# A change to a kernel

A Trainium2 kernel in raw Bass. Each change is traced through the code before it is run; then its result is given, and at the end why.

## The inputs

From the reference program:

~~~python
kernel_name = 'mk_xattn_ffn_d1_seqx_r4_3297f5'
~~~

The reference program's inputs, by name, type and shape:

~~~text
x: float32 [32, 256, 256]
ctx_1024: float32 [32, 77, 256]
L0_xattn_Wq: float32 [256, 256]
L0_xattn_bq: float32 [256]
L0_xattn_Wk: float32 [256, 256]
L0_xattn_bk: float32 [256]
L0_xattn_Wv: float32 [256, 256]
L0_xattn_bv: float32 [256]
L0_xattn_Wo: float32 [256, 256]
L0_xattn_bo: float32 [256]
L0_ffn_w1_w: float32 [1024, 256]
L0_ffn_w1_s: float32 [1024]
L0_ffn_w2_w: float32 [1024, 256]
L0_ffn_w2_s: float32 [1024]
L0_ffn_h1_w: float32 [1024, 1024]
L0_ffn_h1_s: float32 [1024]
L0_ffn_h2_w: float32 [1024, 1024]
L0_ffn_h2_s: float32 [1024]
L0_ffn_w3_w: float32 [256, 1024]
L0_ffn_w3_s: float32 [256]
~~~

## The kernel

This version passes the check below. Parts that the changes do not touch are left out, as marked.

~~~python
from contextlib import ExitStack
import concourse.bass as bass
from concourse import mybir
F32 = mybir.dt.float32
F32R = mybir.dt.float32r
I32 = mybir.dt.int32
ALU = mybir.AluOpType
ACT = mybir.ActivationFunctionType
AX_X = mybir.AxisListType.X
P = 128
B, TQ, TK, D = 32, 256, 77, 256
H = 8
HD = D // H
HID = 1024
TILE = 512
NB = TILE // TQ
NT = B // NB
NQ = TILE // P
KD = D // P
KH = HID // P
HG = H // 4
G2 = 2 * TK
def column_of(head):
    return 2 * (head % 4) + head // 4
SCALE = float(HD) ** -0.5
EPS = 1e-5
MASKED = -3.0e38
CHUNK = 2048
ORDER = [
    ("L1", 0), ("S", 0), ("L1", 1), ("MASK", 0), ("L1", 2), ("MAX", 0), ("S", 1), ("L1", 3), ("SUB", 0),
    ("L1", 4), ("L1", 5), ("L1", 6), ("L1", 7), ("L1E", 0),
    ("EXP", 0), ("MASK", 1), ("MAX", 1), ("SUB", 1), ("EXP", 1), ("SOFT", 0), ("L2", 0), ("SOFT", 1), ("L2", 1),
    ("L2", 2), ("PT", 0), ("PT", 1), ("L2", 3), ("PV", 0), ("PT", 2), ("L2", 4), ("PT", 3),
    ("L2", 5), ("PV", 1), ("L2", 6), ("O", 0), ("CTX", 0), ("L2", 7),
    ("L3", 0), ("LN2S", 0), ("L3", 1), ("L3", 2), ("LN2A", 0), ("LN1S", 0), ("L3", 3), ("L3", 4), ("ROWS", 0),
    ("L3", 5), ("LN1A", 0), ("L3", 6), ("T2", 0), ("L3", 7), ("K", 0), ("V", 0), ("Q", 0), ("L4", 0),
    ("L4", 1),
]
FFN = ("L1", "L1E", "L2", "L3", "L4")
NEXT = ("LN1S", "ROWS", "LN1A", "CTX", "K", "V", "Q")
def steps(f, a, b):
    if f is None:
        return FIRST
    tiles = [(s, n, f if s in FFN else b if s in NEXT else a) for s, n in ORDER]
    return [(s, n, t) for s, n, t in tiles if t is not None]
FIRST = [
    ("K", 0, 0), ("T1", 0, 0), ("V", 0, 0), ("LN1S", 0, 1), ("CHECK", 0, 0), ("Q", 0, 0), ("XLN", 0, 1),
    ("BIAS", 0, 0), ("S", 0, 0), ("MASK", 0, 0), ("MAX", 0, 0), ("CHECK", 1, 0), ("S", 1, 0), ("SUB", 0, 0),
    ("MASK", 1, 0), ("MAX", 1, 0), ("T1", 0, 1), ("EXP", 0, 0), ("SUB", 1, 0), ("CHECK", 2, 0), ("Q", 0, 1),
    ("SOFT", 0, 0), ("EXP", 1, 0), ("SOFT", 1, 0), ("SPIN", 8, 0), ("CHECK", 3, 0), ("PT", 0, 0), ("PT", 1, 0),
    ("PV", 0, 0), ("PT", 2, 0), ("PT", 3, 0), ("CHECK", 4, 0), ("PV", 1, 0), ("CTX", 0, 1), ("CHECK", 5, 0),
    ("O", 0, 0), ("SPIN", 4, 0), ("CHECK", 6, 0), ("LN2S", 0, 0), ("CHECK", 7, 0), ("BIAS", 0, 1), ("K", 0, 1), ("V", 0, 1),
    ("CHECK", 8, 0), ("LN2A", 0, 0), ("SPIN", 4, 0), ("CHECK", 9, 0), ("CHECK", 10, 0), ("T2", 0, 0), ("COUNT", 0, 0),
]
def build_kernel(nc, x, x_t, ctx_t, w_att, vectors, w1, w2, h1, h2, w3, out):
    x_tiles = x.rearrange("(t p j) d -> t p j d", j=NQ, p=P)
    out_tiles = out.rearrange("(t p j) d -> t p j d", j=NQ, p=P)
    ctx_tiles = ctx_t.rearrange("t p k c -> t p (k c)")
    with ExitStack() as es:
        def sem(name):
            return es.enter_context(nc.semaphore(name))
        slab_bytes = 211936
        es.enter_context(nc.sbuf_tensor("slab", [P, slab_bytes // 4], F32))
        base = nc.sbuf_base - slab_bytes
        top = [base]
        def put(name, shape, dt=F32, at=None):
            n = 4
            for s in shape[1:]:
                n *= s
            if at is None:
                at = top[0]
                top[0] += (n + 31) // 32 * 32
                assert top[0] <= base + slab_bytes, (name, top[0] - base)
            return nc.alloc_sbuf_tensor_at(name, shape, dt, offset=at), at
        w1_sb, w1_at = put("w1_sb", [P, KD, HID], F32R)
        w1_bits, _ = put("w1_bits", [P, KD, HID], at=w1_at)
        w2_sb, w2_at = put("w2_sb", [P, KD, HID], F32R)
        w2_bits, _ = put("w2_bits", [P, KD, HID], at=w2_at)
        h1_sb, h1_at = put("h1_sb", [P, KH, HID], F32R)
        h1_bits, _ = put("h1_bits", [P, KH, HID], at=h1_at)
        h2_sb, h2_at = put("h2_sb", [P, KH, HID], F32R)
        h2_bits, _ = put("h2_bits", [P, KH, HID], at=h2_at)
        w3_sb, w3_at = put("w3_sb", [P, KH, D], F32R)
        w3_bits, _ = put("w3_bits", [P, KH, D], at=w3_at)
        a_hi, a_hi_at = put("a_hi", [P, KH, TILE], F32R)
        a_lo, a_lo_at = put("a_lo", [P, KH, TILE], F32R)
        b_hi, b_hi_at = put("b_hi", [P, KH, TILE], F32R)
        b_lo, b_lo_at = put("b_lo", [P, KH, TILE], F32R)
        a_f32, _ = put("a_f32", [P, KH, TILE], at=a_lo_at)
        b_f32, _ = put("b_f32", [P, KH, TILE], at=b_lo_at)
        q_t, _ = put("q_t", [P, HG, TILE], at=b_lo_at + 4096)
        junk = [put(f"junk{i}", [P, CHUNK // 2], at=[a_hi_at, a_lo_at, b_hi_at][i // 4] + 4096 * (i % 4))[0] for i in range(11)]
        ln2_hi, ln2_at = put("ln2_hi", [P, KD, TILE], F32R)
        ln2_lo, _ = put("ln2_lo", [P, KD, TILE], F32R)
        attn_t, _ = put("attn_t", [TK, H, TQ], at=ln2_at)
        w_att_sb, _ = put("w_att_sb", [P, 4, KD, D])
        wq_sb, wk_sb, wv_sb, wo_sb = (w_att_sb[:, i] for i in range(4))
        x_in, _ = put("x_in", [P, NQ, D])
        xln, _ = put("xln", [P, NQ, D])
        ln1_t, _ = put("ln1_t", [P, KD, TILE])
        x1_keep, _ = put("x1_keep", [P, NQ, D])
        out_sb, out_at = put("out_sb", [P, NQ, D])
        ln1_rows, _ = put("ln1_rows", [P, 2, TILE], at=out_at)
        k_t, _ = put("k_t", [P, HG, NB * TK])
        v_sb, v_at = put("v_sb", [TK, NB, D])
        ctx_sb, _ = put("ctx_sb", [P, KD, NB * TK], at=v_at)
        probs, probs_at = put("probs", [P, NQ, H * TK])
        heads_t, _ = put("heads_t", [P, KD, TILE], at=probs_at)
        x1, _ = put("x1", [P, NQ, D], at=probs_at + 2 * H * TK * 4)
        ring = [put(f"ring{i}", [P, P])[0] for i in range(2)]
        id32, _ = put("id32", [P, P])
        mask, _ = put("mask", [P, TK])
        n_small = 4 * KH + 2 * KD
        vec, _ = put("vec", [P, n_small + 3 * D])
# ... lines 115 to 117 left out
        mx, _ = put("mx", [P, NQ, H])
        total, _ = put("total", [P, NQ, H])
        rtotal, _ = put("rtotal", [P, NQ, H])
# ... lines 121 to 123 left out
        rstd2 = put("rstd2", [P, NQ])[0][:]
        ln1_stat, _ = put("ln1_stat", [P, 2, NQ])
        spare, _ = put("spare", [P, 1])
        warm, _ = put("warm", [P, 1])
        eps, _ = put("eps", [P, NQ])
        minus_half, _ = put("minus_half", [P, NQ])
        inexact, _ = put("inexact", [P, 11])
        inexact_max, _ = put("inexact_max", [P, 1])
        inexact_row, _ = put("inexact_row", [P, 1])
        ones, _ = put("ones", [P, 1])
        flag, _ = put("flag", [1, 1], I32)
        rows_dram = nc.dram_tensor("ln1_rows_dram", (2, TILE), F32, kind="Internal").ap()
        fb = es.enter_context(nc.psum_tensor("ffn_banks", [P, 4, 512], F32))
        ab = es.enter_context(nc.psum_tensor("att_banks", [P, 4, 512], F32))
        x_loaded, x2_loaded, ctx_loaded, stored = sem("x_loaded"), sem("x2_loaded"), sem("ctx_loaded"), sem("stored")
        kv_w_loaded, q_w_loaded, o_w_loaded = sem("kv_w_loaded"), sem("q_w_loaded"), sem("o_w_loaded")
        vec_loaded, rows_vec_loaded = sem("vec_loaded"), sem("rows_vec_loaded")
        piece_loaded = [sem(f"piece_loaded{i}") for i in range(11)]
        ring_loaded = [sem("ring_loaded0"), sem("ring_loaded1")]
        ring_used = sem("ring_used")
        const_set, id_ready = sem("const_set"), sem("id_ready")
        dve_consts = sem("dve_consts")
        checked, max_checked, row_summed = sem("checked"), sem("max_checked"), sem("row_summed")
        w_kept, h1_kept, h2_kept, w3_kept = sem("w_kept"), sem("h1_kept"), sem("h2_kept"), sem("w3_kept")
        flag_summed, flag_ready = sem("flag_summed"), sem("flag_ready")
        ln_stats = [sem("ln1_stats"), sem("ln2_stats")]
        ln_mv = [sem("ln1_mv"), sem("ln2_mv")]
        ln_veps = [sem("ln1_veps"), sem("ln2_veps")]
        ln_rstd = [sem("ln1_rstd"), sem("ln2_rstd")]
        ln_ready = [sem("ln1_ready"), sem("ln2_ready")]
# ... lines 154 to 156 left out
        t1_ready, ln1t_done, k_ready, v_ready = sem("t1_ready"), sem("ln1t_done"), sem("k_ready"), sem("v_ready")
        k_done, v_done, q_ready, q_done = sem("k_done"), sem("v_done"), sem("q_ready"), sem("q_done")
# ... lines 159 to 163 left out
        x_biased, x1_done, x1_kept = sem("x_biased"), sem("x1_done"), sem("x1_kept")
# ... lines 165 to 169 left out
        l4_ready, out_scaled, out_ready = sem("l4_ready"), sem("out_scaled"), sem("out_ready")
        pieces = []
        for dram, bits, kept, cols, done in ((w1, w1_bits, w1_sb, HID, w_kept), (w2, w2_bits, w2_sb, HID, w_kept),
                                             (h1, h1_bits, h1_sb, HID, h1_kept), (h2, h2_bits, h2_sb, HID, h2_kept),
                                             (w3, w3_bits, w3_sb, D, w3_kept)):
# ... lines 175 to 179 left out
        NP = len(pieces)
        def low_halves(n):
            return pieces[n][1].bitcast(mybir.dt.uint16).rearrange("p (c two) -> p c two", two=2)[:, :, 0]
        def general_chunks(step, n):
            if step == "L1":
                return [w[:, k, n * P:(n + 1) * P] for w in (w1, w2) for k in range(KD)]
            if step in ("L2", "L3"):
                w = h1 if step == "L2" else h2
                return [w[:, k, n * P:(n + 1) * P] for k in range(KH)]
            if step == "L4":
                return [w3[:, k, c * P:(c + 1) * P] for _ in range(2) for c in range(KD) for k in range(KH)]
            return []
        CHUNKS = sum(len(general_chunks(s, n)) for s, n in ORDER if s in FFN)
        chunk_base = {}
        at = 0
# ... lines 195 to 198 left out
        block = es.enter_context(nc.Block())
        def whole_program(eng, one_pass):
            with eng.Fori(0, NT - 2) as f:
                one_pass(f, f + 1, f + 2)
            one_pass(NT - 2, NT - 1, None)
            one_pass(NT - 1, None, None)
        @block.sync
        def _(sp):
            def load_x(t):
                sp.dma_start(x_in[:], x_tiles[bass.ds(t, 1)].rearrange("a p j d -> (a p) j d")).then_inc(x_loaded, 16)
            def load_xt(t):
                sp.dma_start(ln1_t[:], x_t[bass.ds(t, 1)].rearrange("a p k q -> (a p) k q")).then_inc(xt_loaded, 16)
            def write_rows(t):
                sp.wait_ge(ln_rstd[0], 2 * t + 2)
                sp.dma_start(rows_dram.rearrange("s (p j) -> p s j", p=P), ln1_stat[:]).then_inc(rows_written, 16)
            def load_rows(t):
                sp.wait_ge(rows_written, 16 * (t + 1))
                src = rows_dram.rearrange("s q -> (s q)").unsqueeze(0).broadcast_to([P, 2 * TILE])
                sp.dma_start(ln1_rows[:].rearrange("p s q -> p (s q)"), src).then_inc(rows_loaded, 16)
            def load_ctx(t):
                src = ctx_tiles[t] if isinstance(t, int) else ctx_tiles[bass.ds(t, 1)].rearrange("a p c -> (a p) c")
                sp.dma_start(ctx_sb[:].rearrange("p k c -> p (k c)"), src).then_inc(ctx_loaded, 16)
            def load_piece(c):
                sp.dma_start(pieces[c][1], pieces[c][0]).then_inc(piece_loaded[c], 16)
            def keep_piece(c):
                sp.wait_ge(checked, c + 1)
                sp.dma_start(pieces[c][2].bitcast(F32), pieces[c][1]).then_inc(pieces[c][3], 16)
            def one_pass(f, a, b, general):
                for step, n, t in steps(f, a, b):
                    if step in FFN and general:
                        for i, src in enumerate(general_chunks(step, n)):
                            c = chunk_base[step, n] + i
                            sp.wait_ge(ring_used, CHUNKS * f + c + 1)
                            sp.dma_start(ring[c % 2][:], src).then_inc(ring_loaded[c % 2], 16)
                    if step == "CHECK":
                        keep_piece(n)
                    if step == "CTX":
                        sp.wait_ge(pv_ready, NB * t)
                        load_ctx(t)
                        if f is not None:
                            sp.wait_ge(x1_done, t)
                            load_x(t)
                            load_xt(t)
                    if step == "LN1S" and f is not None:
                        write_rows(t)
                    if step == "ROWS":
                        sp.wait_ge(stored, 16 * f + 16)
                        load_rows(t)
                    if step == "L4" and n == 1:
                        sp.wait_ge(out_ready, 2 * f + 4)
                        dst = out_tiles[f] if isinstance(f, int) else out_tiles[bass.ds(f, 1)].rearrange("a p j d -> (a p) j d")
                        sp.dma_start(dst, out_sb[:]).then_inc(stored, 16)
            sp.dma_start(x_in[:], x_tiles[0]).then_inc(x_loaded, 16)
            load_ctx(0)
            sp.dma_start(w_att_sb[:, 1:3], w_att[:, 1:3]).then_inc(kv_w_loaded, 16)
            sp.dma_start(vec[:, 0:n_small + D], vectors[:, 0:n_small + D]).then_inc(vec_loaded, 16)
            sp.dma_start(w_att_sb[:, 0], w_att[:, 0]).then_inc(q_w_loaded, 16)
            sp.dma_start(x1_keep[:], x_tiles[1]).then_inc(x2_loaded, 16)
            load_piece(0)
            load_piece(1)
            sp.dma_start(vec[:, n_small + D:], vectors[:, n_small + D:]).then_inc(rows_vec_loaded, 16)
            sp.dma_start(w_att_sb[:, 3], w_att[:, 3]).then_inc(o_w_loaded, 16)
            for c in range(2, NP):
                load_piece(c)
            one_pass(None, 0, 1, False)
            sp.wait_ge(flag_ready, 1)
            count = sp.value_load(flag[0:1, 0:1], min_val=0, max_val=1 << 23)
            with sp.If(count < 1):
                whole_program(sp, lambda f, a, b: one_pass(f, a, b, False))
            with sp.Else():
                whole_program(sp, lambda f, a, b: one_pass(f, a, b, True))
            sp.wait_ge(stored, 16 * (NT + 1))
        @block.tensor
        def _(pe):
            def product(psum, w_sb, rows, hi, lo, ready, base_n, w_is_moving=False):
                for k in range(rows):
                    if ready is not None:
                        pe.wait_ge(ready, base_n + k + 1)
                    for part, x_ap in enumerate((hi(k), lo(k))):
                        left, right = (x_ap, w_sb(k)) if w_is_moving else (w_sb(k), x_ap)
                        mm = nc.tensor.matmul(psum, left, right, start=(k == 0 and part == 0),
                                              stop=(k == rows - 1 and part == 1))
                return mm
            def product_general(psum, c, f, rows, hi, lo, ready, base_n, w_is_moving=False):
                for k in range(rows):
                    if ready is not None:
                        pe.wait_ge(ready, base_n + k + 1)
                    pe.wait_ge(ring_loaded[(c + k) % 2], (16 * (CHUNKS // 2)) * f + 16 * ((c + k) // 2 + 1))
                    for part, x_ap in enumerate((hi(k).bitcast(F32), lo(k).bitcast(F32))):
                        w_ap = ring[(c + k) % 2][:]
                        left, right = (x_ap, w_ap) if w_is_moving else (w_ap, x_ap)
                        mm = nc.tensor.matmul(psum, left, right, start=(k == 0 and part == 0),
                                              stop=(k == rows - 1 and part == 1))
                    mm.then_inc(ring_used, 1)
                return mm
            def signal(sem_, general):
                if general:
                    nc.tensor.drain().then_inc(sem_, 1)
            def spin(count):
                for _ in range(count):
                    nc.tensor.matmul(fb[:, 3, 0:P], id32[:], id32[:], start=True, stop=True)
            def one_pass(f, a, b, general):
                for step, n, t in steps(f, a, b):
                    c0 = chunk_base.get((step, n))
                    if step == "L1":
# ... lines 304 to 306 left out
                        if n == 1:
                            pe.wait_ge(out_scaled, 2 * f + 2)
                        for i, (w_sb, used, ready) in enumerate(((w1_sb, silu_done, gate_ready), (w2_sb, up_used, up_ready))):
                            if n >= 2:
# ... lines 311 to 316 left out
                            else:
                                product(bank, lambda k: w_sb[:, k, n * P:(n + 1) * P], KD, hi, lo, None, 0).then_inc(ready, 1)
                    if step in ("L2", "L3"):
                        w_sb, src_hi, src_lo, h_done, ready, own = (
# ... lines 321 to 381 left out
                    if step == "Q":
                        pe.wait_ge(ln1t_done, t + 1)
                        if f is None:
                            pe.wait_ge(q_w_loaded, 16)
# ... lines 386 to 393 left out
                    if step == "S":
                        if n == 0:
                            pe.wait_ge(q_done, t + 1)
                            pe.wait_ge(k_done, t + 1)
                            pe.wait_ge(v_done, t + 1)
# ... lines 399 to 410 left out
                    if step == "PT":
                        if n % 2 == 0:
                            pe.wait_ge(probs_ready, NB * t + n // 2 + 1)
                        if n == 0:
                            pe.wait_ge(s_copied, NB * t + NB)
                            pe.wait_ge(masked, NB * t + NB)
                        if n == 1 and f is None:
                            pe.wait_ge(q_done, 2)
                        if n == 3:
                            pe.wait_ge(heads_done, NB * t + 1)
                        pair = (2, 0, 0, 2)[n]
                        for h in range(H):
                            mm = nc.tensor.transpose(ab[0:TK, pair + h // 4, (h % 4) * P:(h % 4 + 1) * P],
                                                     probs[:, n, column_of(h) * TK:(column_of(h) + 1) * TK], id32[:])
# ... lines 425 to 441 left out
                                mm = nc.tensor.matmul(ab[:, 2 + j // 2, (j % 2) * D:(j % 2 + 1) * D],
                                                      heads_t[:, k, j * P:(j + 1) * P], wo_sb[:, k, :],
                                                      start=(k == 0), stop=(k == KD - 1))
                        mm.then_inc(o_ready, 1)
                    if step == "T2":
                        pe.wait_ge(ln_ready[1], t + 1)
                        for k in range(KD):
                            for j in range(NQ):
                                mm = nc.tensor.transpose(ab[:, k, j * P:(j + 1) * P], xln[:, j, k * P:(k + 1) * P], id32[:])
                        mm.then_inc(t2_ready, 1)
                    if step == "SPIN":
                        spin(n)
            pe.wait_ge(id_ready, 1)
            spin(12)
            pe.wait_ge(kv_w_loaded, 16)
            one_pass(None, 0, 1, False)
            spin(4)
            pe.wait_ge(row_summed, 1)
            nc.tensor.matmul(fb[0:1, 0, 0:1], inexact_row[:], ones[:], start=True, stop=True).then_inc(flag_summed, 1)
            pe.wait_ge(flag_ready, 1)
            count = pe.value_load(flag[0:1, 0:1], min_val=0, max_val=1 << 23)
            with pe.If(count < 1):
                whole_program(pe, lambda f, a, b: one_pass(f, a, b, False))
            with pe.Else():
                whole_program(pe, lambda f, a, b: one_pass(f, a, b, True))
        @block.scalar
        def _(act):
            def one_pass(f, a, b):
                for step, n, t in steps(f, a, b):
                    if step == "CHECK":
                        act.wait_ge(piece_loaded[n], 16)
                        nc.scalar.activation(junk[n][:].bitcast(mybir.dt.bfloat16), low_halves(n), ACT.Copy,
                                             accum_out=inexact[:, n:n + 1]).then_inc(checked, 1)
                    if step == "L1":
                        act.wait_ge(gate_ready, KH * f + n + 1)
                        nc.scalar.activation(a_f32[:, n, :], fb[:, 2 * (n % 2), :], ACT.Silu,
                                             scale=s1_sb[:, n:n + 1]).then_inc(silu_done, 1)
                    if step == "L1" and n == 0:
                        act.wait_ge(x1_done, f + 1)
                        act.wait_ge(out_ready, 2 * f + 2)
                        if a is not None:
                            act.wait_ge(x_biased, f + 2)
                        nc.scalar.copy(x1_keep[:], x1[:]).then_inc(x1_kept, 1)
                    if (step == "L1" and n > 0) or step == "L1E":
                        m = n - 1 if step == "L1" else KH - 1
                        act.wait_ge(up_used, KH * f + m + 1)
                        nc.scalar.copy(a_hi[:, m, :], a_f32[:, m, :]).then_inc(h1_hi_done, 1)
                    if step in ("L2", "L3"):
                        f32, hi, scale, ready, done = ((b_f32, b_hi, h1s_sb, l2_ready, gelu2_done) if step == "L2"
                                                       else (a_f32, a_hi, h2s_sb, l3_ready, gelu3_done))
                        act.wait_ge(ready, KH * f + n + 1)
                        nc.scalar.activation(f32[:, n, :], fb[:, n % 4, :], ACT.Gelu, scale=scale[:, n:n + 1])
                        nc.scalar.activation(hi[:, n, :], fb[:, n % 4, :], ACT.Gelu, scale=scale[:, n:n + 1]).then_inc(done, 1)
                    if step == "T1":
                        act.wait_ge(t1_ready, t + 1)
                        halves = slice(0, 1) if t == 0 else slice(0, 2)
                        nc.scalar.copy(ln1_t[:, halves].rearrange("p k (q j) -> p k j q", j=NQ),
                                       ab[:, halves, :].rearrange("p k (j q) -> p k j q", j=NQ)).then_inc(ln1t_done, 1)
                    if step == "K":
                        act.wait_ge(k_ready, t + 1)
                        for g in range(HG):
                            op = nc.scalar.activation(k_t[:, g, :], ab[:, 2, g * NB * TK:(g + 1) * NB * TK],
                                                      ACT.Identity, bias=bk_sb[:, g:g + 1])
                        op.then_inc(k_done, 1)
                    if step == "Q":
                        if f is None and t == 1:
                            act.wait_ge(s_ready, NB)
                        for g in range(HG):
                            act.wait_ge(q_ready, HG * t + g + 1)
                            op = nc.scalar.activation(q_t[:, g, :], ab[:, g, :], ACT.Identity, bias=bq_sb[:, g:g + 1])
                        op.then_inc(q_done, 1)
                    if step == "S":
                        act.wait_ge(s_ready, NB * t + n + 1)
                        if n == 1 and not (isinstance(t, int) and t == 0):
                            act.wait_ge(x1_kept, t)
                        nc.scalar.copy(probs[:, 2 * n + 1, :].rearrange("p (h x) -> p h x", h=4),
                                       ab[:, :, G2:2 * G2]).then_inc(s_copied, 1)
                    if step == "EXP":
                        act.wait_ge(shifted, NB * t + n + 1)
                        nc.scalar.activation(probs[:, 2 * n:2 * n + 2, :], probs[:, 2 * n:2 * n + 2, :],
                                             ACT.Exp, scale=SCALE).then_inc(exp_done, 1)
# ... lines 523 to 531 left out
                    if step == "PV":
                        act.wait_ge(pv_ready, NB * t + n + 1)
                        nc.scalar.copy(heads_t[:].rearrange("p g (j b q) -> p b g j q", j=NQ, b=NB)[:, n],
                                       ab[:, (2, 0)[n], :].rearrange("p (g q j) -> p g j q", g=HG, j=NQ)).then_inc(heads_done, 1)
                    if step == "T2":
                        act.wait_ge(t2_ready, t + 1)
                        nc.scalar.copy(ln2_hi[:], ab[:, 0:2, :]).then_inc(ln2hi_done, 1)
            act.wait_ge(dve_consts, 1)
            nc.scalar.activation(warm[:], eps[:, 0:1], ACT.Exp)
            act.wait_ge(vec_loaded, 16)
            one_pass(None, 0, 1)
            whole_program(act, one_pass)
        @block.vector
        def _(dve):
            def ln_stats_of(src, i, a):
                for j in range(NQ):
                    op = nc.vector.bn_stats(st[i][:, j, :], src[:, j, :])
                op.then_inc(ln_stats[i], 1)
                dve.wait_ge(ln_stats[i], a + 1)
                nc.vector.memset(spare[:], 0.0)
                for j in range(NQ):
                    op = nc.vector.bn_aggr(mv[i][:, j, :], st[i][:, j, :])
                op.then_inc(ln_mv[i], 1)
            def ln_apply(src, i, a):
                dve.wait_ge(ln_rstd[i], 2 * a + 2 if i == 0 else a + 1)
                scale = ln1_stat[:, 1, :] if i == 0 else rstd2
                for j in range(NQ):
                    op = nc.vector.tensor_scalar(xln[:, j, :], src[:, j, :], mv[i][:, j, 0:1], scale[:, j:j + 1],
                                                 ALU.subtract, ALU.mult)
                op.then_inc(ln_ready[i], 1)
            def ln1_apply_transposed(a):
                def row(i):
                    return ln1_rows[:, i:i + 1, :].broadcast_to([P, KD, TILE])
                dve.wait_ge(xt_loaded, 16 * (a + 1))
                dve.wait_ge(rows_loaded, 16 * (a + 1))
                nc.vector.tensor_tensor(ln1_t[:], ln1_t[:], row(0), ALU.subtract).then_inc(centered, 1)
                dve.wait_ge(centered, a - 1)
                nc.vector.tensor_tensor(ln1_t[:], ln1_t[:], row(1), ALU.mult).then_inc(ln1t_done, 1)
            def heads_of(n):
                return probs[:, 2 * n:2 * n + 2, :].rearrange("p j (h c) -> p (j h) c", h=H)
            def per_head(t, n):
                return t[:, 2 * n:2 * n + 2, :].rearrange("p j h -> p (j h)")
            def over_keys(t, n):
                return per_head(t, n).unsqueeze(2).broadcast_to([P, 2 * H, TK])
            def one_pass(f, a, b):
                for step, n, t in steps(f, a, b):
                    if step == "COUNT":
                        dve.wait_ge(checked, NP)
                        nc.vector.tensor_reduce(inexact_max[:], inexact[:], AX_X, ALU.max).then_inc(max_checked, 1)
                        dve.wait_ge(max_checked, 1)
                        nc.vector.tensor_scalar(inexact_row[:], inexact_max[:], 0.0, 1.0, ALU.not_equal, ALU.mult)\
                            .then_inc(row_summed, 1)
                        dve.wait_ge(flag_summed, 1)
                        nc.vector.tensor_copy(flag[:], fb[0:1, 0, 0:1]).then_inc(flag_ready, 1)
                    if step == "L1":
                        dve.wait_ge(up_ready, KH * f + n + 1)
                        dve.wait_ge(silu_done, KH * f + n + 1)
                        nc.vector.scalar_tensor_tensor(out=a_f32[:, n, :], in0=fb[:, 2 * (n % 2) + 1, :], scalar=s2_sb[:, n:n + 1],
                                                       in1=a_f32[:, n, :], op0=ALU.mult, op1=ALU.mult).then_inc(up_used, 1)
# ... lines 591 to 597 left out
                                                    else (a_f32, a_hi, a_lo, gelu3_done, h3_done))
                        dve.wait_ge(ready, KH * f + n + 1)
                        nc.vector.tensor_tensor(lo[:, n, :], f32[:, n, :], hi[:, n, :].bitcast(F32), ALU.subtract).then_inc(done, 1)
                    if step == "L4":
                        dve.wait_ge(l4_ready, 2 * f + n + 1)
                        if n == 0:
                            dve.wait_ge(stored, 16 * f + 16)
                        nc.vector.tensor_tensor(out_sb[:, 2 * n:2 * n + 2, :],
                                                fb[:, 2 + n, :].rearrange("p (j d) -> p j d", j=2),
                                                s3_sb.unsqueeze(1).broadcast_to([P, 2, D]), ALU.mult).then_inc(out_scaled, 1)
                    if step == "T1" and t == 0:
                        dve.wait_ge(t1_ready, 1)
                        nc.vector.tensor_copy(ln1_t[:, 1].rearrange("p (q j) -> p j q", j=NQ),
                                              ab[:, 1, :].rearrange("p (j q) -> p j q", j=NQ)).then_inc(t1_dve_done, 1)
                    if step == "V":
                        dve.wait_ge(v_ready, t + 1)
                        nc.vector.tensor_tensor(v_sb[:], ab[0:TK, 3, :].rearrange("p (b d) -> p b d", b=NB),
                                                bv_sb[0:TK].unsqueeze(1).broadcast_to([TK, NB, D]), ALU.add).then_inc(v_done, 1)
                    if step == "MASK":
                        dve.wait_ge(s_copied, NB * t + n + 1)
                        if n == 1 and not (isinstance(t, int) and t == 0):
                            dve.wait_ge(x1_kept, t)
                        nc.vector.tensor_tensor(probs[:, 2 * n, :].rearrange("p (h g c) -> p h g c", h=4, g=HG),
                                                ab[:, :, 0:G2].rearrange("p h (g c) -> p h g c", g=HG),
                                                mask[:].unsqueeze(1).unsqueeze(1).broadcast_to([P, 4, HG, TK]), ALU.add)\
                            .then_inc(masked, 1)
                    if step == "MAX":
                        dve.wait_ge(masked, NB * t + n + 1)
                        nc.vector.tensor_reduce(per_head(mx, n), heads_of(n), AX_X, ALU.max).then_inc(max_done, 1)
                    if step == "SUB":
                        dve.wait_ge(max_done, NB * t + n + 1)
                        nc.vector.tensor_tensor(heads_of(n), heads_of(n), over_keys(mx, n), ALU.subtract).then_inc(shifted, 1)
                    if step == "SOFT":
                        dve.wait_ge(exp_done, NB * t + n + 1)
                        nc.vector.tensor_reduce(per_head(total, n), heads_of(n), AX_X, ALU.add).then_inc(sum_done, 1)
                        dve.wait_ge(sum_done, NB * t + n + 1)
                        nc.vector.reciprocal(per_head(rtotal, n), per_head(total, n)).then_inc(rsum_done, 1)
                        dve.wait_ge(rsum_done, NB * t + n + 1)
                        nc.vector.tensor_tensor(heads_of(n), heads_of(n), over_keys(rtotal, n), ALU.mult).then_inc(probs_ready, 1)
                    if step == "PT" and (f is not None or n >= 2):
                        dve.wait_ge(pt_ready, NQ * t + n + 1)
                        q0 = (n % 2) * P
                        nc.vector.tensor_copy(attn_t[:, 4:8, q0:q0 + P],
                                              ab[0:TK, (2, 0, 0, 2)[n] + 1, :].rearrange("p (h q) -> p h q", h=4))\
                            .then_inc(pt_dve_done, 1)
                    if step == "O":
                        dve.wait_ge(o_ready, t + 1)
                        dve.wait_ge(x_biased, t + 1)
                        if not (isinstance(t, int) and t == 0):
                            dve.wait_ge(x1_kept, t)
                        nc.vector.tensor_tensor(x1[:], ab[:, 2:4, :].rearrange("p c (j d) -> p (c j) d", d=D), x_in[:], ALU.add)\
                            .then_inc(x1_done, 1)
# ... lines 650 to 668 left out
                    if step == "LN1A":
                        ln1_apply_transposed(t)
            nc.vector.memset(ones[:], 1.0).then_inc(out_scaled, 2)
            nc.vector.memset(eps[:], EPS).then_inc(rows_written, 32)
            nc.vector.memset(minus_half[:], -0.5).then_inc(dve_consts, 1)
            nc.vector.memset(flag[:], 0).then_inc(ring_used, 2)
            nc.vector.memset(spare[:], 0.0).then_inc(xt_loaded, 32)
            nc.vector.memset(inexact_max[:], 0.0).then_inc(rows_loaded, 32)
            nc.vector.memset(inexact_row[:], 0.0).then_inc(stored, 16)
            dve.wait_ge(x_loaded, 16)
            ln_stats_of(x_in, 0, 0)
            ln_apply(x_in, 0, 0)
            dve.wait_ge(vec_loaded, 16)
            dve.wait_ge(out_ready, 2)
            one_pass(None, 0, 1)
            dve.wait_ge(rows_vec_loaded, 16)
            whole_program(dve, one_pass)
        @block.gpsimd
        def _(pool):
            def rstd_of(i, a):
                pool.wait_ge(ln_mv[i], a + 1)
                if i == 0 and isinstance(a, int) and a == 1:
                    pool.wait_ge(ln_ready[0], 1)
                nc.gpsimd.tensor_tensor(veps[i][:], mv[i][:, :, 1], eps[:], ALU.add).then_inc(ln_veps[i], 1)
                if i == 0:
                    nc.gpsimd.tensor_copy(ln1_stat[:, 0, :], mv[0][:, :, 0]).then_inc(ln_rstd[0], 1)
                pool.wait_ge(ln_veps[i], a + 1)
                nc.gpsimd.tensor_tensor(ln1_stat[:, 1, :] if i == 0 else rstd2, veps[i][:], minus_half[:], ALU.pow)\
                    .then_inc(ln_rstd[i], 1)
            def add_bias(src):
                nc.gpsimd.tensor_tensor(x_in[:], src, bo_sb.unsqueeze(1).broadcast_to([P, NQ, D]), ALU.add).then_inc(x_biased, 1)
            def one_pass(f, a, b):
                for step, n, t in steps(f, a, b):
                    if step == "LN2S":
                        rstd_of(1, t)
                    if step == "LN1S":
                        rstd_of(0, t)
                        if f is not None:
                            add_bias(x_in[:])
                    if step == "BIAS" and t == 0:
                        pool.wait_ge(ln_ready[0], 1)
                        pool.wait_ge(rows_vec_loaded, 16)
                        add_bias(x_in[:])
                    if step == "BIAS" and t == 1:
                        pool.wait_ge(x1_done, 1)
                        add_bias(x1_keep[:])
                    if step == "L4":
                        half = slice(2 * n, 2 * n + 2)
                        pool.wait_ge(out_scaled, 2 * f + n + 3)
                        if n == 0:
                            pool.wait_ge(x1_kept, f + 1)
                        nc.gpsimd.tensor_tensor(out_sb[:, half, :], out_sb[:, half, :], x1_keep[:, half, :], ALU.add)\
                            .then_inc(out_ready, 1)
            nc.gpsimd.memset(id32[:], 0.0).then_inc(const_set, 1)
            nc.gpsimd.memset(mask[:], 0.0).then_inc(const_set, 1)
            pool.wait_ge(const_set, 2)
            nc.gpsimd.affine_select(out=id32[:], in_=id32[:], compare_op=ALU.not_equal, fill=1.0, base=0,
                                    pattern=[[-1, P]], channel_multiplier=1).then_inc(id_ready, 1)
            nc.gpsimd.affine_select(out=mask[:], in_=mask[:], compare_op=ALU.is_ge, fill=MASKED, base=0,
                                    pattern=[[-1, TK]], channel_multiplier=1).then_inc(out_ready, 2)
            pool.wait_ge(dve_consts, 1)
            rstd_of(0, 0)
            one_pass(None, 0, 1)
            whole_program(pool, one_pass)
def kernel(**inputs):
# ... lines 734 to 737 left out
    def rows(name):
        w = np.asarray(inputs[name]).T
        return np.ascontiguousarray(w.reshape(-1, P, w.shape[1]).transpose(1, 0, 2))
    def per_feature(name):
        return np.asarray(inputs[name]).reshape(-1, P).T
    def over_rows(name):
        v = np.asarray(inputs[name])
        return np.broadcast_to(v, (P, v.shape[0]))
# ... lines 746 to 760 left out
    args = {k: nc.dram_tensor(f"in_{k}", v.shape, mb.dt.from_np(v.dtype), kind="ExternalInput").ap() for k, v in arrays.items()}
    out = nc.dram_tensor("out_0", (B * TQ, D), mb.dt.float32, kind="ExternalOutput").ap()
# ... lines 763 to 766 left out
~~~

## The check

Each version is built for the chip and then run in the instruction-level simulator with its race detector on. The run must end, and the outputs must be finite and agree with the reference within bounds. A version can fail by a data race, a semaphore race, a deadlock, NaN or inf, wrong values, a read of memory that it has not written, or a refusal by the build. The simulator fills memory that was never written with NaN and refuses most reads of bytes that still belong to an earlier tile. The race detector takes semaphore waits and drains, with what follows from them, as order. Queue order serves between TensorE's matmuls and transposes, except in the row-tile case below; on another engine it does not order a compute instruction's write after an earlier compute instruction's read, whatever the distance. It also counts as data races, when nothing orders them, two engines on one PSUM bank and 32-partition quadrant, reads included; two matmuls from different row tiles of one tiling mode into one bank and quadrant; and two Pool instructions in which different Q7 cores both read or both write the same 16 partitions, the cores being counted from each operand's start partition. A wait on an engine's compute instruction covers its earlier compute instructions. Most reads of SBUF or PSUM bytes last written under another tensor's name are refused, padding included.

## Change 1, to the kernel above

~~~diff
--- before.py
+++ after.py
@@ -26,8 +26,10 @@
 EPS = 1e-5
 MASKED = -3.0e38
 CHUNK = 2048
+ACT_CHECKS = (0, 1, 2, 3, 4, 5, 7)
+DVE_CHECKS = (6, 8, 9, 10)
 ORDER = [
-    ("L1", 0), ("S", 0), ("L1", 1), ("MASK", 0), ("L1", 2), ("MAX", 0), ("S", 1), ("L1", 3), ("SUB", 0),
+    ("L1", 0), ("S", 0), ("MASK", 0), ("L1", 1), ("L1", 2), ("MAX", 0), ("S", 1), ("L1", 3), ("SUB", 0),
     ("L1", 4), ("L1", 5), ("L1", 6), ("L1", 7), ("L1E", 0),
     ("EXP", 0), ("MASK", 1), ("MAX", 1), ("SUB", 1), ("EXP", 1), ("SOFT", 0), ("L2", 0), ("SOFT", 1), ("L2", 1),
     ("L2", 2), ("PT", 0), ("PT", 1), ("L2", 3), ("PV", 0), ("PT", 2), ("L2", 4), ("PT", 3),
@@ -44,13 +46,15 @@
     tiles = [(s, n, f if s in FFN else b if s in NEXT else a) for s, n in ORDER]
     return [(s, n, t) for s, n, t in tiles if t is not None]
 FIRST = [
-    ("K", 0, 0), ("T1", 0, 0), ("V", 0, 0), ("LN1S", 0, 1), ("CHECK", 0, 0), ("Q", 0, 0), ("XLN", 0, 1),
-    ("BIAS", 0, 0), ("S", 0, 0), ("MASK", 0, 0), ("MAX", 0, 0), ("CHECK", 1, 0), ("S", 1, 0), ("SUB", 0, 0),
-    ("MASK", 1, 0), ("MAX", 1, 0), ("T1", 0, 1), ("EXP", 0, 0), ("SUB", 1, 0), ("CHECK", 2, 0), ("Q", 0, 1),
-    ("SOFT", 0, 0), ("EXP", 1, 0), ("SOFT", 1, 0), ("SPIN", 8, 0), ("CHECK", 3, 0), ("PT", 0, 0), ("PT", 1, 0),
-    ("PV", 0, 0), ("PT", 2, 0), ("PT", 3, 0), ("CHECK", 4, 0), ("PV", 1, 0), ("CTX", 0, 1), ("CHECK", 5, 0),
-    ("O", 0, 0), ("SPIN", 4, 0), ("CHECK", 6, 0), ("LN2S", 0, 0), ("CHECK", 7, 0), ("BIAS", 0, 1), ("K", 0, 1), ("V", 0, 1),
-    ("CHECK", 8, 0), ("LN2A", 0, 0), ("SPIN", 4, 0), ("CHECK", 9, 0), ("CHECK", 10, 0), ("T2", 0, 0), ("COUNT", 0, 0),
+    ("K", 0, 0), ("T1", 0, 0), ("V", 0, 0), ("LN1S", 0, 1), ("Q", 0, 0), ("XLN", 0, 1),
+    ("S", 0, 0), ("MASK", 0, 0), ("MAX", 0, 0), ("CHECK", 0, 0), ("S", 1, 0), ("SUB", 0, 0), ("SPIN", 7, 0),
+    ("MASK", 1, 0), ("MAX", 1, 0), ("CHECK", 1, 0), ("EXP", 0, 0), ("SUB", 1, 0), ("CHECK", 2, 0), ("EXP", 1, 0),
+    ("T1", 0, 1), ("SPIN", 20, 0), ("BIAS", 0, 0), ("SOFT", 0, 0), ("SOFT", 1, 0),
+    ("PT", 0, 0), ("PT", 1, 0), ("SPIN", 3, 0), ("CHECK", 6, 0),
+    ("PV", 0, 0), ("PT", 2, 0), ("PT", 3, 0), ("SPIN", 2, 0), ("PV", 1, 0), ("CTX", 0, 1), ("SPIN", 2, 0), ("CHECK", 3, 0),
+    ("CHECK", 8, 0), ("O", 0, 0), ("CHECK", 4, 0), ("CHECK", 9, 0), ("CHECK", 5, 0), ("Q", 0, 1), ("ADD", 0, 0), ("LN2S", 0, 0),
+    ("K", 0, 1), ("V", 0, 1), ("CHECK", 10, 0), ("CHECK", 7, 0), ("LN2A", 0, 0), ("BIAS", 0, 1), ("COUNT", 0, 0), ("VADD", 0, 1),
+    ("SPIN", 2, 0), ("T2", 0, 0), ("FLAG", 0, 0), ("KEEP", 0, 0),
 ]
 def build_kernel(nc, x, x_t, ctx_t, w_att, vectors, w1, w2, h1, h2, w3, out):
     x_tiles = x.rearrange("(t p j) d -> t p j d", j=NQ, p=P)
@@ -89,7 +93,7 @@
         a_f32, _ = put("a_f32", [P, KH, TILE], at=a_lo_at)
         b_f32, _ = put("b_f32", [P, KH, TILE], at=b_lo_at)
         q_t, _ = put("q_t", [P, HG, TILE], at=b_lo_at + 4096)
-        junk = [put(f"junk{i}", [P, CHUNK // 2], at=[a_hi_at, a_lo_at, b_hi_at][i // 4] + 4096 * (i % 4))[0] for i in range(11)]
+        junk = [put(f"junk{i}", [P, CHUNK // 2], at=[a_hi_at, a_lo_at, b_hi_at][i // 4] + 4096 * (i % 4))[0] for i in range(8)]
         ln2_hi, ln2_at = put("ln2_hi", [P, KD, TILE], F32R)
         ln2_lo, _ = put("ln2_lo", [P, KD, TILE], F32R)
         attn_t, _ = put("attn_t", [TK, H, TQ], at=ln2_at)
@@ -127,7 +131,7 @@
         warm, _ = put("warm", [P, 1])
         eps, _ = put("eps", [P, NQ])
         minus_half, _ = put("minus_half", [P, NQ])
-        inexact, _ = put("inexact", [P, 11])
+        inexact, _ = put("inexact", [P, len(ACT_CHECKS) + len(DVE_CHECKS)])
         inexact_max, _ = put("inexact_max", [P, 1])
         inexact_row, _ = put("inexact_row", [P, 1])
         ones, _ = put("ones", [P, 1])
@@ -143,7 +147,8 @@
         ring_used = sem("ring_used")
         const_set, id_ready = sem("const_set"), sem("id_ready")
         dve_consts = sem("dve_consts")
-        checked, max_checked, row_summed = sem("checked"), sem("max_checked"), sem("row_summed")
+        act_checked, dve_checked = sem("act_checked"), sem("dve_checked")
+        max_checked, row_summed = sem("max_checked"), sem("row_summed")
         w_kept, h1_kept, h2_kept, w3_kept = sem("w_kept"), sem("h1_kept"), sem("h2_kept"), sem("w3_kept")
         flag_summed, flag_ready = sem("flag_summed"), sem("flag_ready")
         ln_stats = [sem("ln1_stats"), sem("ln2_stats")]
@@ -221,7 +226,8 @@
             def load_piece(c):
                 sp.dma_start(pieces[c][1], pieces[c][0]).then_inc(piece_loaded[c], 16)
             def keep_piece(c):
-                sp.wait_ge(checked, c + 1)
+                checks = DVE_CHECKS if c in DVE_CHECKS else ACT_CHECKS
+                sp.wait_ge(dve_checked if c in DVE_CHECKS else act_checked, checks.index(c) + 1)
                 sp.dma_start(pieces[c][2].bitcast(F32), pieces[c][1]).then_inc(pieces[c][3], 16)
             def one_pass(f, a, b, general):
                 for step, n, t in steps(f, a, b):
@@ -230,8 +236,11 @@
                             c = chunk_base[step, n] + i
                             sp.wait_ge(ring_used, CHUNKS * f + c + 1)
                             sp.dma_start(ring[c % 2][:], src).then_inc(ring_loaded[c % 2], 16)
-                    if step == "CHECK":
-                        keep_piece(n)
+                    if step == "KEEP":
+                        for c in range(NP):
+                            sp.wait_ge(piece_loaded[c], 16)
+                        for c in range(NP):
+                            keep_piece(c)
                     if step == "CTX":
                         sp.wait_ge(pv_ready, NB * t)
                         load_ctx(t)
@@ -242,12 +251,13 @@
                     if step == "LN1S" and f is not None:
                         write_rows(t)
                     if step == "ROWS":
-                        sp.wait_ge(stored, 16 * f + 16)
+                        sp.wait_ge(stored, 32 * f + 32)
                         load_rows(t)
-                    if step == "L4" and n == 1:
-                        sp.wait_ge(out_ready, 2 * f + 4)
+                    if step == "L4":
+                        half = slice(2 * n, 2 * n + 2)
+                        sp.wait_ge(out_ready, 2 * f + n + 3)
                         dst = out_tiles[f] if isinstance(f, int) else out_tiles[bass.ds(f, 1)].rearrange("a p j d -> (a p) j d")
-                        sp.dma_start(dst, out_sb[:]).then_inc(stored, 16)
+                        sp.dma_start(dst[:, half, :], out_sb[:, half, :]).then_inc(stored, 16)
             sp.dma_start(x_in[:], x_tiles[0]).then_inc(x_loaded, 16)
             load_ctx(0)
             sp.dma_start(w_att_sb[:, 1:3], w_att[:, 1:3]).then_inc(kv_w_loaded, 16)
@@ -263,11 +273,11 @@
             one_pass(None, 0, 1, False)
             sp.wait_ge(flag_ready, 1)
             count = sp.value_load(flag[0:1, 0:1], min_val=0, max_val=1 << 23)
-            with sp.If(count < 1):
+            with sp.If(count > 0):
+                whole_program(sp, lambda f, a, b: one_pass(f, a, b, True))
+            with sp.Else():
                 whole_program(sp, lambda f, a, b: one_pass(f, a, b, False))
-            with sp.Else():
-                whole_program(sp, lambda f, a, b: one_pass(f, a, b, True))
-            sp.wait_ge(stored, 16 * (NT + 1))
+            sp.wait_ge(stored, 32 * (NT + 1))
         @block.tensor
         def _(pe):
             def product(psum, w_sb, rows, hi, lo, ready, base_n, w_is_moving=False):
@@ -415,7 +425,7 @@
                             pe.wait_ge(s_copied, NB * t + NB)
                             pe.wait_ge(masked, NB * t + NB)
                         if n == 1 and f is None:
-                            pe.wait_ge(q_done, 2)
+                            pe.wait_ge(ln1t_done, 2)
                         if n == 3:
                             pe.wait_ge(heads_done, NB * t + 1)
                         pair = (2, 0, 0, 2)[n]
@@ -445,19 +455,22 @@
                         mm.then_inc(o_ready, 1)
                     if step == "T2":
                         pe.wait_ge(ln_ready[1], t + 1)
+                        if f is None:
+                            pe.wait_ge(q_done, 2)
                         for k in range(KD):
                             for j in range(NQ):
                                 mm = nc.tensor.transpose(ab[:, k, j * P:(j + 1) * P], xln[:, j, k * P:(k + 1) * P], id32[:])
                         mm.then_inc(t2_ready, 1)
                     if step == "SPIN":
                         spin(n)
+                    if step == "FLAG":
+                        pe.wait_ge(row_summed, 1)
+                        nc.tensor.matmul(fb[0:1, 0, 0:1], inexact_row[:], ones[:], start=True, stop=True).then_inc(flag_summed, 1)
+                        spin(4)
             pe.wait_ge(id_ready, 1)
             spin(12)
             pe.wait_ge(kv_w_loaded, 16)
             one_pass(None, 0, 1, False)
-            spin(4)
-            pe.wait_ge(row_summed, 1)
-            nc.tensor.matmul(fb[0:1, 0, 0:1], inexact_row[:], ones[:], start=True, stop=True).then_inc(flag_summed, 1)
             pe.wait_ge(flag_ready, 1)
             count = pe.value_load(flag[0:1, 0:1], min_val=0, max_val=1 << 23)
             with pe.If(count < 1):
@@ -468,10 +481,11 @@
         def _(act):
             def one_pass(f, a, b):
                 for step, n, t in steps(f, a, b):
-                    if step == "CHECK":
+                    if step == "CHECK" and n in ACT_CHECKS:
                         act.wait_ge(piece_loaded[n], 16)
+                        i = ACT_CHECKS.index(n)
                         nc.scalar.activation(junk[n][:].bitcast(mybir.dt.bfloat16), low_halves(n), ACT.Copy,
-                                             accum_out=inexact[:, n:n + 1]).then_inc(checked, 1)
+                                             accum_out=inexact[:, i:i + 1]).then_inc(act_checked, 1)
                     if step == "L1":
                         act.wait_ge(gate_ready, KH * f + n + 1)
                         nc.scalar.activation(a_f32[:, n, :], fb[:, 2 * (n % 2), :], ACT.Silu,
@@ -575,12 +589,18 @@
                 return per_head(t, n).unsqueeze(2).broadcast_to([P, 2 * H, TK])
             def one_pass(f, a, b):
                 for step, n, t in steps(f, a, b):
+                    if step == "CHECK" and n in DVE_CHECKS:
+                        dve.wait_ge(piece_loaded[n], 16)
+                        i = len(ACT_CHECKS) + DVE_CHECKS.index(n)
+                        nc.vector.tensor_reduce(inexact[:, i:i + 1], low_halves(n), AX_X, ALU.max).then_inc(dve_checked, 1)
                     if step == "COUNT":
-                        dve.wait_ge(checked, NP)
+                        dve.wait_ge(act_checked, len(ACT_CHECKS))
+                        dve.wait_ge(dve_checked, len(DVE_CHECKS))
                         nc.vector.tensor_reduce(inexact_max[:], inexact[:], AX_X, ALU.max).then_inc(max_checked, 1)
                         dve.wait_ge(max_checked, 1)
                         nc.vector.tensor_scalar(inexact_row[:], inexact_max[:], 0.0, 1.0, ALU.not_equal, ALU.mult)\
                             .then_inc(row_summed, 1)
+                    if step == "FLAG":
                         dve.wait_ge(flag_summed, 1)
                         nc.vector.tensor_copy(flag[:], fb[0:1, 0, 0:1]).then_inc(flag_ready, 1)
                     if step == "L1":
@@ -601,15 +621,22 @@
                     if step == "L4":
                         dve.wait_ge(l4_ready, 2 * f + n + 1)
                         if n == 0:
-                            dve.wait_ge(stored, 16 * f + 16)
+                            dve.wait_ge(stored, 32 * f + 32)
                         nc.vector.tensor_tensor(out_sb[:, 2 * n:2 * n + 2, :],
                                                 fb[:, 2 + n, :].rearrange("p (j d) -> p j d", j=2),
                                                 s3_sb.unsqueeze(1).broadcast_to([P, 2, D]), ALU.mult).then_inc(out_scaled, 1)
+                        if a is None:
+                            half = slice(2 * n, 2 * n + 2)
+                            dve.wait_ge(out_scaled, 2 * f + n + 3)
+                            if n == 0:
+                                dve.wait_ge(x1_kept, f + 1)
+                            nc.vector.tensor_tensor(out_sb[:, half, :], out_sb[:, half, :], x1_keep[:, half, :], ALU.add)\
+                                .then_inc(out_ready, 1)
                     if step == "T1" and t == 0:
                         dve.wait_ge(t1_ready, 1)
                         nc.vector.tensor_copy(ln1_t[:, 1].rearrange("p (q j) -> p j q", j=NQ),
                                               ab[:, 1, :].rearrange("p (j q) -> p j q", j=NQ)).then_inc(t1_dve_done, 1)
-                    if step == "V":
+                    if (step == "V" and (f is not None or t == 0)) or step == "VADD":
                         dve.wait_ge(v_ready, t + 1)
                         nc.vector.tensor_tensor(v_sb[:], ab[0:TK, 3, :].rearrange("p (b d) -> p b d", b=NB),
                                                 bv_sb[0:TK].unsqueeze(1).broadcast_to([TK, NB, D]), ALU.add).then_inc(v_done, 1)
@@ -640,7 +667,7 @@
                         nc.vector.tensor_copy(attn_t[:, 4:8, q0:q0 + P],
                                               ab[0:TK, (2, 0, 0, 2)[n] + 1, :].rearrange("p (h q) -> p h q", h=4))\
                             .then_inc(pt_dve_done, 1)
-                    if step == "O":
+                    if (step == "O" and f is not None) or step == "ADD":
                         dve.wait_ge(o_ready, t + 1)
                         dve.wait_ge(x_biased, t + 1)
                         if not (isinstance(t, int) and t == 0):
@@ -674,7 +701,7 @@
             nc.vector.memset(flag[:], 0).then_inc(ring_used, 2)
             nc.vector.memset(spare[:], 0.0).then_inc(xt_loaded, 32)
             nc.vector.memset(inexact_max[:], 0.0).then_inc(rows_loaded, 32)
-            nc.vector.memset(inexact_row[:], 0.0).then_inc(stored, 16)
+            nc.vector.memset(inexact_row[:], 0.0).then_inc(stored, 32)
             dve.wait_ge(x_loaded, 16)
             ln_stats_of(x_in, 0, 0)
             ln_apply(x_in, 0, 0)
@@ -711,8 +738,9 @@
                         add_bias(x_in[:])
                     if step == "BIAS" and t == 1:
                         pool.wait_ge(x1_done, 1)
+                        pool.wait_ge(ln_ready[1], 1)
                         add_bias(x1_keep[:])
-                    if step == "L4":
+                    if step == "L4" and a is not None:
                         half = slice(2 * n, 2 * n + 2)
                         pool.wait_ge(out_scaled, 2 * f + n + 3)
                         if n == 0:
~~~

### Trace

1. Hunks in order.
- `ACT_CHECKS` and `DVE_CHECKS` split pieces 0..10. In `ORDER`, `("MASK", 0)` moves before `("L1", 1)`.
- `FIRST` is reordered. It moves `Q` of tile 1 after `O`, `BIAS` and the checks, and adds `ADD`, `VADD`, `FLAG` and `KEEP`.
- `junk` shrinks to 8, and `inexact` stays 7+4 = 11 columns.
- `checked` becomes `act_checked` and `dve_checked`.
- SP: piece keeping goes to `KEEP`. Stores are split in halves, with `stored` stepping 32 per pass. The branch becomes `count > 0`.
- PE: PT 1 waits `ln1t_done`, T2 waits `q_done`, and the flag matmul moves to `FLAG`.
- DVE: four reduces, final-pass residual adds, V 1 as `VADD`, O 0 as `ADD`. `stored` is seeded with 32.
- Pool: BIAS 1 gains a wait on `ln_ready[1]`, and L4 is skipped when `a is None`.

2. Does each check index match its issue order? In `FIRST` the checks run 0,1,2,6,3,8,4,9,5,10,7. ACT takes 0,1,2,3,4,5,7, which is `ACT_CHECKS`, and DVE takes 6,8,9,10, which is `DVE_CHECKS`. `keep_piece(7)` waits `act_checked` 7, and `keep_piece(8)` waits `dve_checked` 2. Each in-place DMA follows its reader, and `piece_loaded[c]` 16 orders it after its load. All loads are issued before `one_pass`, so the checks do not depend on KEEP.

3. Junk space: the largest ACT index is 7, so `junk[7]` exists at `a_lo_at + 12288`. A 2048-element bf16 write fills its 4096 bytes. The DVE reduce has no junk output. It reads `low_halves(n)`, uint16 from SBUF, and writes one fp32 column. A maximum of unsigned values is nonzero exactly when some low half is nonzero, which is legal and correct. Columns 0..6 and 7..10 are all written before COUNT, whose waits are 7 and 4.

4. MASK 0 in the main order: DVE waits `s_copied` NB*t+1. ACT reaches S 0 after L1 0, and PE issues S 0 after L1 0 and before L1 1. The wait needs DVE only up to L1 0, so there is no cycle with DVE L1 1. MASK 0 overwrites the bytes of `heads_t`. PE's earlier O matmuls precede S 0 on PE, and `s_ready` then `s_copied` carries that order.

5. Banks in `FIRST`: T1 1 writes `ab` 0,1, and its PE body is partly left out. Its place directly after S 1 is unchanged apart from spins in `fb` bank 3. ACT copies both halves and raises `ln1t_done` to 2. PT 0 writes banks 2,3 after `s_copied` and `masked`. PT 1 writes banks 0,1, and `pe.wait_ge(ln1t_done, 2)` covers the ACT copy. Q 1 has not yet used those banks, so dropping `q_done` there is sound.

6. Does Q 1 after O overwrite a live bank 0 or 1? PT 2 used both and PV 1 used bank 0. PV 1 consumes the `attn_t` copies of PT 2, and O consumes the `heads_t` copy of PV 1. The waits of PV and O are in left-out lines and those steps keep their relative order. Q 1 follows O on PE and inherits them. ACT writes `q_t` after `s_ready` 2, when tile 0's S has finished. `ln1_t` still holds tile 1, since `load_xt` runs first in the main pass, after `pv_ready` 4.

7. T2 rewrites banks 0,1, which ACT reads in Q 1. The added `pe.wait_ge(q_done, 2)` closes this. ACT meets Q 1 before T2, so there is no circular wait.

8. `ADD` reads banks 2,3 after `o_ready` 1 and `x_biased` 1. The next PE writers are K 1 and V 1. Their waits are left out, but O then K 1 was the earlier adjacency too, and ADD comes before V 1, COUNT and VADD on DVE. If K 1 waits `x1_done`, DVE reaches it without needing K 1. Pool gives `x_biased` 1 at BIAS 0 after `ln_ready[0]` and `rows_vec_loaded`, with no dependence on ADD.

9. `VADD` writes `v_sb`, which shares bytes with `ctx_sb`. K 1 and V 1 read `ctx_sb` on PE, and `v_ready` 2 covers both. SP loads that context after `pv_ready` 2, so tile 0's `v_sb` is no longer needed. The main S waits `v_done` 2 before using bank 3 or `v_sb`.

10. Is there a cycle among COUNT, FLAG and T2? COUNT needs ACT CHECK 7, after ACT Q 1 and K 1. These need PE Q 1 and K 1, which need nothing of DVE beyond ADD on the printed lines. PE T2 needs LN2A, before COUNT. PE FLAG needs `row_summed`, and DVE FLAG comes after. The flag matmul is in `fb` bank 0 and the later spins in bank 3, so DVE's flag read meets no collision. L1 writes bank 0 after `flag_ready`.

11. BIAS 1: Pool issues LN2S 0 first, DVE's LN2A uses its result, and then Pool passes `ln_ready[1]` 1 and `x1_done` 1. ADD's read of `x_in` is covered by the latter. ACT's overwrite of `x1_keep` waits `x_biased` 2.

12. `stored` by hand: the seed is 32. Pass 0 waits 32, then two stores bring 64. Pass 1 waits 64. Pass 15 waits 512 and ends at 544, while the last wait is 32*17 = 544. The Trainium skill's DMA page warns that intermediate counts with two DMAs in flight prove nothing. Here every wait equals the total issued so far, because the pass's own stores cannot start before `out_ready` 2f+3. ROWS overwriting `out_sb` is therefore covered as well. The halves are disjoint in SBUF and DRAM.

13. Final pass, f=15: `out_ready` stands at 32 from Pool. DVE waits `stored` 512, hence after Pool's increments, then scales (`out_scaled` 33), waits it, waits `x1_kept` 16, and adds, giving 33. SP waits 33. The second half gives 34. Could ACT's wait on 32 be met by a DVE increment? ACT's `x1_kept` increment follows that wait and DVE waits for it, so the two are ordered. Pool's skip matches, since `a` is None only there; pass 14 has a=15.

14. Branches: `count > 0` selects the general path on SP, and PE's `count < 1` selects the plain one, so they are complementary. Slicing `dst[:, half, :]` gives [128,2,256] in both the int and register forms. `xln` overwritten in LN2A follows `o_ready`, hence T1 1's reads on PE.

15. Weighing: no fault appears. The riskiest new access is Q 1 and then T2 on banks 0,1, closed by O's place before Q 1 and by `pe.wait_ge(q_done, 2)`. What remains is left-out PE waits for K, Q and T1. The forecast is that the version runs to the end with correct values.

Verdict before the run: it passes the check (chance of passing: 82 in 100).

### Result

The version passed the check.

## Why change 1 passed

A near version read memory that it had not written, or went out of bounds:

~~~text
RuntimeError: Attempt to read data for sbuf tensor joined3_77 (id: 35) accessed memory that's uninitialized
~~~

From that version to this one (the hunks that bear on the fault; 2 others are left out):

~~~diff
--- before.py
+++ after.py
@@ -27,7 +27,6 @@
 MASKED = -3.0e38
 CHUNK = 2048
-JOINED = {3: 4, 7: 8}
-ACT_CHECKS = (0, 1, 2, 3, 5, 7)
-DVE_CHECKS = (6, 9, 10)
+ACT_CHECKS = (0, 1, 2, 3, 4, 5, 7)
+DVE_CHECKS = (6, 8, 9, 10)
 ORDER = [
     ("L1", 0), ("S", 0), ("MASK", 0), ("L1", 1), ("L1", 2), ("MAX", 0), ("S", 1), ("L1", 3), ("SUB", 0),
@@ -51,9 +50,9 @@
     ("S", 0, 0), ("MASK", 0, 0), ("MAX", 0, 0), ("CHECK", 0, 0), ("S", 1, 0), ("SUB", 0, 0), ("SPIN", 7, 0),
     ("MASK", 1, 0), ("MAX", 1, 0), ("CHECK", 1, 0), ("EXP", 0, 0), ("SUB", 1, 0), ("CHECK", 2, 0), ("EXP", 1, 0),
-    ("T1", 0, 1), ("SPIN", 20, 0), ("JOIN", 3, 0), ("BIAS", 0, 0), ("SOFT", 0, 0), ("SOFT", 1, 0),
-    ("PT", 0, 0), ("PT", 1, 0), ("SPIN", 3, 0), ("CHECK", 6, 0), ("JOIN", 7, 0),
+    ("T1", 0, 1), ("SPIN", 20, 0), ("BIAS", 0, 0), ("SOFT", 0, 0), ("SOFT", 1, 0),
+    ("PT", 0, 0), ("PT", 1, 0), ("SPIN", 3, 0), ("CHECK", 6, 0),
     ("PV", 0, 0), ("PT", 2, 0), ("PT", 3, 0), ("SPIN", 2, 0), ("PV", 1, 0), ("CTX", 0, 1), ("SPIN", 2, 0), ("CHECK", 3, 0),
-    ("CHECK", 9, 0), ("O", 0, 0), ("CHECK", 5, 0), ("CHECK", 10, 0), ("Q", 0, 1), ("ADD", 0, 0), ("LN2S", 0, 0),
-    ("K", 0, 1), ("V", 0, 1), ("CHECK", 7, 0), ("LN2A", 0, 0), ("BIAS", 0, 1), ("COUNT", 0, 0), ("VADD", 0, 1),
+    ("CHECK", 8, 0), ("O", 0, 0), ("CHECK", 4, 0), ("CHECK", 9, 0), ("CHECK", 5, 0), ("Q", 0, 1), ("ADD", 0, 0), ("LN2S", 0, 0),
+    ("K", 0, 1), ("V", 0, 1), ("CHECK", 10, 0), ("CHECK", 7, 0), ("LN2A", 0, 0), ("BIAS", 0, 1), ("COUNT", 0, 0), ("VADD", 0, 1),
     ("SPIN", 2, 0), ("T2", 0, 0), ("FLAG", 0, 0), ("KEEP", 0, 0),
 ]
@@ -95,6 +94,5 @@
         b_f32, _ = put("b_f32", [P, KH, TILE], at=b_lo_at)
         q_t, _ = put("q_t", [P, HG, TILE], at=b_lo_at + 4096)
-        junk = [put(f"junk{i}", [P, CHUNK // 2], at=[a_hi_at, a_lo_at, b_hi_at][i // 4] + 4096 * (i % 4))[0] for i in range(11)]
-        joined = {n: put(f"joined{n}", [P, CHUNK // 2], at=b_hi_at + 8192 + 4096 * i)[0] for i, n in enumerate(JOINED)}
+        junk = [put(f"junk{i}", [P, CHUNK // 2], at=[a_hi_at, a_lo_at, b_hi_at][i // 4] + 4096 * (i % 4))[0] for i in range(8)]
         ln2_hi, ln2_at = put("ln2_hi", [P, KD, TILE], F32R)
         ln2_lo, _ = put("ln2_lo", [P, KD, TILE], F32R)
@@ -486,12 +483,7 @@
                 for step, n, t in steps(f, a, b):
                     if step == "CHECK" and n in ACT_CHECKS:
-                        if n in JOINED:
-                            pass
-                            bits = joined[n][:].bitcast(mybir.dt.uint16)
-                        else:
-                            act.wait_ge(piece_loaded[n], 16)
-                            bits = low_halves(n)
+                        act.wait_ge(piece_loaded[n], 16)
                         i = ACT_CHECKS.index(n)
-                        nc.scalar.activation(junk[n][:].bitcast(mybir.dt.bfloat16), bits, ACT.Copy,
+                        nc.scalar.activation(junk[n][:].bitcast(mybir.dt.bfloat16), low_halves(n), ACT.Copy,
                                              accum_out=inexact[:, i:i + 1]).then_inc(act_checked, 1)
                     if step == "L1":
@@ -745,9 +737,4 @@
                         pool.wait_ge(rows_vec_loaded, 16)
                         add_bias(x_in[:])
-                    if step == "JOINX":
-                        pool.wait_ge(piece_loaded[n], 16)
-                        pool.wait_ge(piece_loaded[JOINED[n]], 16)
-                        nc.gpsimd.tensor_tensor(joined[n][:].bitcast(mybir.dt.uint16), low_halves(n), low_halves(JOINED[n]), ALU.max)\
-                            .then_inc(joined_done, 1)
                     if step == "BIAS" and t == 1:
                         pool.wait_ge(x1_done, 1)
~~~

The weight checks could most easily have broken, because `inexact` decides the branch and every byte it is computed from must have been written first.

In the passing version ACT does `act.wait_ge(piece_loaded[n], 16)` and then reads `low_halves(n)`, bytes that SP's load DMA filled. DVE takes pieces 6, 8, 9 and 10 with the same kind of wait, `dve.wait_ge(piece_loaded[n], 16)`. No intermediate buffer lies between load and check.

The near version let ACT read `joined[n]` for pieces 3 and 7. Its schedule lists `("JOIN", 3, 0)`, but the Pool branch that writes the buffer tests `step == "JOINX"`, which no entry of the list matches. The writer is therefore never emitted. The reader has `pass` where a wait would stand, so nothing holds it back either. ACT's check 3 comes before check 7, and the message names `joined3_77` as uninitialized, which fits exactly.

The deciding rule comes from the stated check and the message: most reads of memory never written are refused, ACT's read of `joined3_77` among them. In the passing version columns 0 to 6 and 7 to 10 of `inexact` are all written, and COUNT waits for 7 and 4 increments before reading them.

The trace in hindsight. The forecast was right. Steps 2 and 3 decided the part that the near version tests: every check has an engine, follows its own piece's load, and fills its column of `inexact`. Two side remarks are loose, without effect on the verdict: step 1 puts `Q` of tile 1 after the checks, yet `("CHECK", 10, 0)` and `("CHECK", 7, 0)` follow it, and step 8 calls O then K 1 the adjacency in both versions, yet on PE `Q` of tile 1 now stands between them. The recount holds: `junk[7]` at 12288 bytes past `a_lo_at`, `stored` from 32 to 544, and `out_ready` at 32 before the last pass and 34 after it. Steps 5, 6 and 8 rested partly on left-out PE lines for T1, PV, O, K and V. The pass settles those doubts for the simulator: no race on `ab` banks 0 to 3, and no cycle through ADD. Behaviour on a chip is not run.

To carry over. When a change moves checks between engines or through a helper buffer driven by a step list, match each step name in the list to a branch that emits the writer, and find a wait on the data's producer before each reader.
